# A change to a kernel

A Trainium2 kernel in raw Bass. Each change is traced through the code before it is run; then its result is given, and at the end why.

## The inputs

From the reference program:

~~~python
kernel_name = 'mk_recurrent_d1_jaxref_r4_8a5df0'
~~~

The reference program's inputs, by name, type and shape:

~~~text
L0_attn_hidden_states: float32 [8, 512, 512]
L0_attn_Wqkv_w: float32 [4096, 512]
L0_attn_Wqkv_b: float32 [4096]
L0_attn_lambda_q1: float32 [128]
L0_attn_lambda_k1: float32 [128]
L0_attn_lambda_q2: float32 [128]
L0_attn_lambda_k2: float32 [128]
L0_attn_subln_w: float32 [256]
L0_attn_out_w: float32 [512, 2048]
L0_attn_out_b: float32 [512]
L0_ffn_weight: float32 [512, 512]
L0_ffn_bias: float32 [512]
~~~

## The kernel

This version passes the check below. Parts that the changes do not touch are left out, as marked.

~~~python
import math
from contextlib import ExitStack
import concourse.bass as bass
from concourse import mybir
F32 = mybir.dt.float32
F16 = mybir.dt.float16
BF16 = mybir.dt.bfloat16
I32 = mybir.dt.int32
ALU = mybir.AluOpType
ACT = mybir.ActivationFunctionType
AX = mybir.AxisListType
MAX_REDUCE = bass.bass_isa.ReduceOp.max
P = 128
B, S, HID = 8, 512, 512
NT = S // P
NC = HID // P
G = 4
CH = 4096
D = 128
E = 2 * D
QC, KC, VC = 0, 16, 24
OC = 16
STEPS = 8
NS = G * STEPS
LAYER = 1
LAMBDA_INIT = 0.8 - 0.6 * math.exp(-0.3 * LAYER)
EPS = 1e-5
EXP_MASK = 0x7F800000
X_SCALE = 16.0
# ... lines 30 to 35 stand in the diff
    steps = [[] for _ in range(NS)]
    for g in (1, 2, 3):
        for s in range(STEPS):
            kind, j = PROJ[s]
            steps[(g - 1) * STEPS + s].append((kind, g, j))
# ... lines 41 to 48 stand in the diff
        steps[last + 1] += [("xT", 0, 2), ("xT", 0, 3)]
# ... lines 50 to 56 stand in the diff
assert len(PROLOGUE) % 2 == 0 and FILLS_0 % 2 == 0 and FILLS_B % 2 == 0
HI_B = sum(t[0] in ("q", "k", "xT") for s in schedule(True, True) for t in s)
HI_PRO = sum(t[0] in ("q", "k", "xT") for t in PROLOGUE)
class Part:
    def __init__(self, eng, b, has_prev=True, has_next=True):
        self.b, self.prev, self.next = b, has_prev, has_next
        looped = not isinstance(b, int)
        keep = eng.snap if looped else (lambda v: v)
        self.step0 = keep(b * NS)
        if looped:
            self.fill0 = keep(b * FILLS_B + (len(PROLOGUE) + FILLS_0 - FILLS_B))
        else:
            self.fill0 = len(PROLOGUE) + (FILLS_0 + (b - 1) * FILLS_B if b else 0)
        self.v0 = keep(b * 8 + 2)
        self.hi0 = keep(b * HI_B + HI_PRO)
        self.blk0 = keep(b * NT)
        self.steps = schedule(has_prev, has_next)
        self.order = [t for s in self.steps for t in s]
        self.first = [sum(map(len, self.steps[:s])) for s in range(NS)]
    def fill(self, kind, g, j):
        if kind in ("q", "k", "v") and g == 0 and self is not None:
            return self.fill0 + (PROJ.index((kind, j)) - len(PROJ))
        return self.fill0 + self.order.index((kind, g, j))
def build(nc, x_d, wqkv_d, bqkv_d, lq1_d, lk1_d, lq2_d, lk2_d, sub_d, ow_d, ob_d, fw_d, fb_d, out_d):
# ... lines 81 to 83 left out
    with ctx:
        def sb(name, shape, dt):
            return ctx.enter_context(nc.sbuf_tensor(name, shape, dt))
        def sem(name):
            return ctx.enter_context(nc.semaphore(name))
# ... lines 89 to 99 left out
        xin = sb("xin", [P, NT, HID], F32)
        aq = sb("aq", [P, NT, HID], BF16)
        aqT = sb("aqT", [P, NC, P], BF16)
        gate = sb("gate", [P, NT, HID], F32)
        t1 = sb("t1", [P, HID], F32)
        t2 = sb("t2", [P, HID], F32)
        pp = sb("pp", [P, 2, S], F32)
        pT = sb("pT", [P, 2, S], F16)
        on = sb("on", [P, 2, E], F32)
        junk = sb("junk", [P, E], BF16)
# ... lines 110 to 122 stand in the diff
        bgrp = sb("bgrp", [P, G, 8], F32)
        bound = sb("bound", [P, G, 8], F32)
        scl = sb("scl", [P, G, 8], F32)
        bsc = sb("bsc", [P, G, 8], F32)
        ssc = sb("ssc", [P, 16], F32)
        small = sb("small", [P, 64], F32)
# ... lines 129 to 133 left out
        apart = small[:, 40:41]
# ... lines 135 to 141 left out
        sumsq = sb("sumsq", [P, 1], F32)
        norm = sb("norm", [P, 4], F32)
        stats = sb("stats", [P, 6], F32)
        mv = sb("mv", [P, 2], F32)
        rstd = sb("rstd", [P, 2], F32)
        am = sb("am", [P, 2, 16], F32)
        ps = ctx.enter_context(nc.psum_tensor("ps", [P, 8, 512], F32))
        fbank = [ps[:, 0, :], ps[:, 1, :]]
        sc_ps = ps[:, 2:4, :]
        pT_ps = ps[:, 4, :]
        oT_ps = ps[:, 5, :]
        o_ps = [ps[:, 6, 0:E], ps[:, 7, 0:E]]
# ... lines 154 to 159 left out
        ld_x = sem("ld_x")
        ld_res = sem("ld_res")
        res_free = sem("res_free")
# ... lines 163 to 165 left out
        su_red = sem("su_red")
        su_scale = sem("su_scale")
        su_exp = sem("su_exp")
        su_bT = sem("su_bT")
        su_pe = sem("su_pe")
# ... lines 171 to 176 stand in the diff
        recip_done = sem("recip_done")
        coef_done = sem("coef_done")
        comb_done = sem("comb_done")
        pT_done = sem("pT_done")
        pT_hi = sem("pT_hi")
        pT_lo = sem("pT_lo")
        pv_done = sem("pv_done")
        sq_done = sem("sq_done")
# ... lines 185 to 191 left out
        oT_lo = sem("oT_lo")
        fill_done = sem("fill_done")
        fill_hi = sem("fill_hi")
        fill_free = sem("fill_free")
        v_hi = sem("v_hi")
        v_lo = sem("v_lo")
        tanh_done = sem("tanh_done")
        gate_done = sem("gate_done")
        gated = sem("gated")
        summed = sem("summed")
        stat1 = sem("stat1")
        stat2 = sem("stat2")
        veps = sem("veps")
        rstd_done = sem("rstd_done")
        xn_done = sem("xn_done")
        q_link = sem("q_link")
        q_done = sem("q_done")
        block = ctx.enter_context(nc.Block())
        def wait(eng, s, value):
            if isinstance(value, int) and value <= 0:
                return
            eng.wait_ge(s, value)
        def slot(n):
            base = heads if n < 8 else qkv
            return base[:, (n % 8) * 1024:(n % 8 + 1) * 1024].rearrange("p (a n) -> p a n", a=2)
# ... lines 217 to 225 left out
        def batches(eng, body):
            body(Part(eng, 0, has_prev=False))
            with eng.Fori(1, B - 1) as b:
                body(Part(eng, b))
            body(Part(eng, B - 1, has_next=False))
        @block.sync
        def _(sp):
            sp.dma_start(bnat[0:32, :], bqkv_d.rearrange("(c p) -> c p", p=P)).then_inc(ld_small, 16)
            sp.dma_start(bnat[32:34, :], sub_d.rearrange("(c p) -> c p", p=P)).then_inc(ld_small, 16)
            def load_w(n):
                c = tile_chunk(n)
                sp.dma_start(slot(n), wqkv_d[c * P:(c + 2) * P, :].rearrange("(a p) h -> p a h", p=P))\
# ... lines 238 to 240 left out
            for n, v in enumerate((lq1_d, lk1_d, lq2_d, lk2_d)):
                sp.dma_start(pp[:, 0, n * D:(n + 1) * D], v.partition_broadcast(P)).then_inc(ld_lam, 16)
            sp.dma_start(vbias[:].rearrange("p g e -> p (g e)"),
                         bqkv_d[VC * P:CH].partition_broadcast(P)).then_inc(ld_bias, 16)
            sp.dma_start(obias[:], ob_d.partition_broadcast(P)).then_inc(ld_bias, 16)
            sp.dma_start(fbias[:], fb_d.partition_broadcast(P)).then_inc(ld_bias, 16)
            for n in range(4, 16):
                load_w(n)
            sp.dma_start(gate[:], fw_d.rearrange("(k p) h -> p k h", p=P)).then_inc(ld_fw, 16)
            sp.dma_start(xin[:], x_v[0]).then_inc(ld_x, 16)
            for n in range(8):
                sp.wait_ge(su_req, n // 4 + 2)
                sp.wait_ge(su_pe, 2 * (n + 1))
                nb, half = n // 2, n % 2
                sp.dma_start(slot(n), ow_d[nb * P:(nb + 1) * P, half * 1024:(half + 1) * 1024]
                             .rearrange("p (a n) -> p a n", a=2)).then_inc(ld_ow[n], 16)
            def store(part, k, blk0):
                sp.dma_start(xres[:], x_v[part, :, k, :]).then_inc(ld_res, 16)
# ... lines 259 to 267 stand in the diff
                        store(part.b - 1, k, part.blk0 - NT)
            batches(sp, body)
            for k in range(NT):
                store(B - 1, k, (B - 1) * NT)
            sp.wait_ge(res_free, 16 + 16 * B * NT)
        @block.tensor
        def _(pe):
            mm, tr = nc.tensor.matmul, nc.tensor.transpose
            def split3(out, pairs):
                n = len(pairs)
                for j, ((ah, al), (bh, bl)) in enumerate(pairs):
                    mm(out, ah, bh, start=j == 0, stop=False)
                    mm(out, ah, bl, start=False, stop=False)
                    last = mm(out, al, bh, start=False, stop=j == n - 1)
                return last
            def fill(part, kind, g, j, n, parity):
# ... lines 284 to 290 left out
                elif kind == "v":
# ... lines 292 to 298 left out
                elif kind == "xT":
                    for a in range(NC):
                        last = tr(bank[:, a * P:(a + 1) * P], xin[:, j, a * P:(a + 1) * P], ident[:])
                elif kind == "aT":
                    half = bank.bitcast(BF16)
                    for a in range(NC):
                        last = tr(half[:, a * P:(a + 1) * P], aq[:, j, a * P:(a + 1) * P], identb[:])
                elif kind == "ffn":
                    for a in range(NC):
                        last = mm(bank, aqT[:, a, :], wffn[:, a, :], start=a == 0, stop=a == NC - 1)
# ... lines 309 to 312 left out
                last.then_inc(fill_done, 1)
            def scores(g, s, step):
                i, h = s // 2, s % 2
                w = (i + 1) * P
                wait(pe, exp_done, step)
                for m in range(2):
                    q, k = qT[g % 2], kT[g % 2]
                    tok = slice(i * P, w)
                    out = sc_ps[:, m, 0:w]
# ... lines 322 to 328 stand in the diff
                h = s % 2
                wait(pe, on_done, step + 1)
                for e in range(2):
                    last = tr(oT_ps[:, (2 * h + e) * P:(2 * h + e + 1) * P], on[:, h, e * P:(e + 1) * P], ident[:])
                if h == 1:
                    last.then_inc(oT_done, 1)
            def attend(g, s, step):
                i = s // 2
                wait(pe, pT_hi, step + 1)
                wait(pe, pT_lo, step + 1)
                wait(pe, on_done, step - 1)
                v = vv[g % 2]
                split3(o_ps[s % 2], [((pT[:, 0, k * P:(k + 1) * P], pT[:, 1, k * P:(k + 1) * P]),
                                      (v[:, 0, k, :], v[:, 1, k, :])) for k in range(i + 1)])\
# ... lines 343 to 349 stand in the diff
                pe.wait_ge(ld_w[t], 16)
                for a in range(2):
                    wait(pe, su_free, n - 7)
                    for c in range(NC):
                        last = tr(ps[:, n % 8, c * P:(c + 1) * P], slot(t)[:, a, c * P:(c + 1) * P], ident[:])
                    last.then_inc(su_pe, 1)
                    n += 1
            for k in range(NT):
                pe.wait_ge(q_done, k + 1)
                wait(pe, su_free, n - 7)
                half = ps[:, n % 8, :].bitcast(BF16)
                for c in range(NC):
                    last = tr(half[:, c * P:(c + 1) * P], aq[:, k, c * P:(c + 1) * P], identb[:])
                last.then_inc(su_pe, 1)
                n += 1
            for t in range(8):
                pe.wait_ge(ld_ow[t], 16)
                for a in range(2):
                    wait(pe, su_free, n - 7)
                    for c in range(4):
                        last = tr(ps[:, n % 8, c * P:(c + 1) * P], slot(t)[:, a, c * P:(c + 1) * P], ident[:])
# ... lines 371 to 373 left out
            for n, (kind, g, j) in enumerate(PROLOGUE):
                if kind == "xT":
                    pe.wait_ge(xn_done, j + 1)
                elif n == NT:
                    pe.wait_ge(fill_free, NT)
                fill(None, kind, g, j, n, n % 2)
            pe.wait_ge(fill_free, len(PROLOGUE) - 4)
            scores(0, 0, 0)
            def body(part):
                for s in range(NS):
                    g, r = s // STEPS, s % STEPS
                    step = part.step0 + s
                    if s + 1 < NS or part.next:
                        g1, r1 = (s + 1) // STEPS % G, (s + 1) % STEPS
                        if r1 < 2:
                            nxt = part.fill0 + (len(part.order) - len(PROJ)) if s + 1 == NS else \
                                part.fill("k", g1, 0)
                            if g1 == 0:
                                wait(pe, fill_free, nxt + (4 if r1 == 0 else 6))
                            else:
                                wait(pe, fill_free, part.fill("q", g1, 1 if r1 == 0 else 3) + 1)
                        scores(g1, r1, step + 1)
                    wait(pe, comb_done, step + 1)
                    for k in range(r // 2 + 1):
                        last = tr(pT_ps[:, k * P:(k + 1) * P], pp[:, 0, k * P:(k + 1) * P], ident[:])
                    last.then_inc(pT_done, 1)
                    for a, (kind, gg, j) in enumerate(part.steps[s]):
                        local = part.first[s] + a
                        if kind == "xT":
                            wait(pe, xn_done, part.blk0 + (NT + j + 1))
                        elif kind == "k" and gg == 0 and j == 0:
                            wait(pe, fill_free, part.fill0 + (part.order.index(("xT", 0, NT - 1)) + 1))
                        elif kind == "aT":
# ... lines 407 to 430 stand in the diff
            run = nc.scalar.activation
            act.wait_ge(su_req, 1)
            run(lamv[:, 2:4], lamv[:, 0:2], ACT.Exp).then_inc(su_exp, 1)
            n = 0
            hi = 0
            for t in range(16):
                g, kind = t // 4, t % 4
                act.wait_ge(su_scale, g + 1)
                for a in range(2):
                    act.wait_ge(su_pe, n + 1)
                    c = tile_chunk(t) + a
                    run(wqkv[:, 0, :, c * P:(c + 1) * P], ps[:, n % 8, :].rearrange("p (a n) -> p a n", a=NC),
                        ACT.Copy, scale=scl[:, g, 2 * kind + a:2 * kind + a + 1]).then_inc(su_hi, 1)
                    n += 1
            n += NT
            act.wait_ge(su_scale, G + 1)
            for t in range(8):
                nb, half = t // 2, t % 2
                for a in range(2):
                    act.wait_ge(su_pe, n + 1)
                    v = ps[:, n % 8, :].rearrange("p (c e n) -> p e c n", c=2, e=2)
                    c0 = half * 8 + a * 4
                    w = wout[:, 0, c0:c0 + 4, nb * P:(nb + 1) * P].rearrange("p (c e) n -> p e c n", e=2)
                    for e in range(2):
                        last = run(w[:, e], v[:, e], ACT.Copy, scale=subs[:, e:e + 1])
                    last.then_inc(su_hi, 1)
                    n += 1
            def fill(part, kind, g, j, n, parity, nhi, nv, blk):
                bank = fbank[parity]
                if kind in ("q", "k"):
                    act.wait_ge(fill_done, n + 1)
                    run(dst(kind, g, j, 0), bank, ACT.Identity, bias=bsc[:, g, scol(kind, g, j):scol(kind, g, j) + 1])\
                        .then_inc(fill_hi, 1)
                elif kind == "xT":
                    act.wait_ge(fill_done, n + 1)
                    run(xT[:, 0, :, j * P:(j + 1) * P], bank.rearrange("p (a n) -> p a n", a=NC),
                        ACT.Copy, scale=X_SCALE).then_inc(fill_hi, 1)
                elif kind == "v":
                    act.wait_ge(fill_free, n + 1)
                    run(vv[g % 2][:, 0, 2 * j:2 * j + 2, :], v32[:], ACT.Copy).then_inc(v_hi, 1)
                elif kind == "ffn":
                    act.wait_ge(fill_free, n + 1)
                    run(t2[:], t1[:], ACT.Tanh, scale=0.5).then_inc(tanh_done, 1)
            def exps(g, s, step):
                w = (s // 2 + 1) * P
                wait(act, ebias_done, step + 1)
                for m in range(2):
                    c = 4 * g + 2 * (s % 2) + m
                    last = run(pp[:, m, 0:w], sc_ps[:, m, 0:w], ACT.Exp, bias=ebias[:, m:m + 1],
                               scale=ssc[:, c:c + 1], accum_out=psum_l[:, s % 2, m:m + 1])
                last.then_inc(exp_done, 1)
            def normalised(s, step):
                wait(act, norm_done, step + 1)
                run(on[:, s % 2, :], o_ps[s % 2], ACT.Copy, scale=norm[:, 2:3]).then_inc(on_done, 1)
            def heads_hi(g, i, pair):
                wait(act, oT_done, pair + 1)
                run(oT[:, 0, 4 * g:4 * g + 4, i * P:(i + 1) * P], oT_ps.rearrange("p (c n) -> p c n", c=4), ACT.Copy)\
                    .then_inc(oT_hi, 1)
            for n, (kind, g, j) in enumerate(PROLOGUE):
                fill(None, kind, g, j, n, n % 2, 0, 0, 0)
            exps(0, 0, 0)
            def body(part):
                pair0 = part.step0 // 2 if isinstance(part.step0, int) else act.snap(part.b * (NS // 2))
                for s in range(NS):
                    g, r = s // STEPS, s % STEPS
                    step = part.step0 + s
                    if s or part.prev:
                        normalised((s - 1) % STEPS, step - 1)
                    w = (r // 2 + 1) * P
                    wait(act, pT_done, step + 1)
                    run(pT[:, 0, 0:w], pT_ps[:, 0:w], ACT.Copy, scale=sigma).then_inc(pT_hi, 1)
                    if s + 1 < NS or part.next:
                        exps((s + 1) // STEPS % G, (s + 1) % STEPS, step + 1)
# ... lines 504 to 514 stand in the diff
        @block.vector
        def _(dve):
            ts, tt, stt = nc.vector.tensor_scalar, nc.vector.tensor_tensor, nc.vector.scalar_tensor_tensor
            links = [0]
            def link(ins):
                links[0] += 1
                ins.then_inc(su_link, 1)
                dve.wait_ge(su_link, links[0])
            def power_scale(out, value, power):
# ... lines 524 to 545 stand in the diff
                last = nc.vector.tensor_copy(bgrp[:, :, col:col + c1 // G],
                                             bT[:, c0:c0 + c1].rearrange("p (g c) -> p g c", g=G))
            link(last)
            link(stt(out=babs[:], in0=bgrp[:], scalar=-1.0, in1=bgrp[:], op0=ALU.mult, op1=ALU.max))
            def scan(g):
                for t in range(4 * g, 4 * g + 4):
                    dve.wait_ge(ld_w[t], 16)
                    last = nc.vector.tensor_reduce(out=amax[:, g, 2 * (t % 4):2 * (t % 4) + 2], in_=slot(t),
                                                   axis=AX.X, op=ALU.max, apply_absolute_value=True)
                link(last)
                stt(out=bound[:, g, :], in0=amax[:, g, :], scalar=float(HID), in1=babs[:, g, :],
                    op0=ALU.mult, op1=ALU.add).then_inc(su_req, 1)
            def scales(g):
                dve.wait_ge(su_red, g + 1)
                v6, v7 = amax[:, g, 6:7], amax[:, g, 7:8]
                link(tt(v6, v6, v7, ALU.max))
                link(nc.vector.tensor_copy(v7, v6))
                power_scale(scl[:, g, :], amax[:, g, :], 10)
                ts(bsc[:, g, :], bgrp[:, g, :], X_SCALE, None, ALU.mult)
                for m in range(4):
                    last = tt(ssc[:, 4 * g + m:4 * g + m + 1], scl[:, g, 2 + m:3 + m],
                              scl[:, g, m % 2:m % 2 + 1], ALU.mult)
                link(last)
                tt(bsc[:, g, :], bsc[:, g, :], scl[:, g, :], ALU.mult).then_inc(su_scale, 1)
            def low(t, n):
                g, kind = t // 4, t % 4
                for a in range(2):
                    dve.wait_ge(su_hi, n + a + 1)
                    c = tile_chunk(t) + a
                    stt(out=wqkv[:, 1, :, c * P:(c + 1) * P], in0=ps[:, (n + a) % 8, :].rearrange("p (a n) -> p a n", a=NC),
                        scalar=scl[:, g, 2 * kind + a:2 * kind + a + 1], in1=wqkv[:, 0, :, c * P:(c + 1) * P],
                        op0=ALU.mult, op1=ALU.subtract).then_inc(su_free, 1)
            dve.wait_ge(ld_lam, 64)
            for m in range(2):
                last = tt(pp[:, 1, m * D:(m + 1) * D], pp[:, 0, 2 * m * D:(2 * m + 1) * D],
                          pp[:, 0, (2 * m + 1) * D:(2 * m + 2) * D], ALU.mult)
            link(last)
            nc.vector.tensor_reduce(out=lamv[:, 0:2], in_=pp[:, 1, 0:2 * D].rearrange("p (m d) -> p m d", m=2),
                                    axis=AX.X, op=ALU.add).then_inc(su_req, 1)
            scan(0)
            for g in range(G):
                scales(g)
                if g + 1 < G:
                    scan(g + 1)
# ... lines 590 to 597 stand in the diff
                nc.vector.tensor_copy(wffn[:, :, k * P:(k + 1) * P],
                                      ps[:, n % 8, :].bitcast(BF16)[:, 0:512].rearrange("p (a n) -> p a n", a=NC))\
                    .then_inc(su_free, 1)
            for t in range(8):
                dve.wait_ge(ld_ow[t], 16)
                last = nc.vector.tensor_reduce(out=oamax[:, t:t + 1], in_=slot(t), axis=AX.XY, op=ALU.max,
                                               apply_absolute_value=True)
            link(last)
            nc.vector.tensor_reduce(out=otmp[:, 1:2], in_=bT[:, 32:34], axis=AX.X, op=ALU.max, apply_absolute_value=True)
            nc.vector.tensor_reduce(out=otmp[:, 0:1], in_=oamax[:, 0:8], axis=AX.X, op=ALU.max).then_inc(su_req, 1)
            dve.wait_ge(su_red, G + 1)
            link(tt(otmp[:, 4:5], otmp[:, 2:3], otmp[:, 3:4], ALU.mult))
            power_scale(otmp[:, 5:6], otmp[:, 4:5], 14)
            link(nc.vector.reciprocal(otmp[:, 6:7], otmp[:, 5:6]))
            ts(cout, otmp[:, 6:7], 0.5 / ON_SCALE, None, ALU.mult)
            ts(subs, bT[:, 32:34], otmp[:, 5:6], 1.0 - LAMBDA_INIT, ALU.mult, ALU.mult).then_inc(su_scale, 1)
            dve.wait_ge(su_exp, 1)
            link(tt(lamv[:, 4:5], lamv[:, 2:3], lamv[:, 3:4], ALU.subtract))
            link(ts(lamv[:, 5:6], lamv[:, 4:5], LAMBDA_INIT, None, ALU.add))
            link(ts(neglam, lamv[:, 5:6], -1.0, None, ALU.mult))
            link(tt(lamv[:, 6:7], lamv[:, 5:6], neglam, ALU.max))
            link(ts(lamv[:, 7:8], lamv[:, 6:7], float(S), 1.0, ALU.mult, ALU.add))
            power_scale(sigma, lamv[:, 7:8], 14)
            link(ts(eg, scl[:, :, 6], sigma, None, ALU.mult))
            link(tt(eg, eg, eg, ALU.mult))
            link(ts(eg, eg, EPS * (X_SCALE / ON_SCALE) ** 2, None, ALU.mult))
            link(nc.vector.reciprocal(ssc[:], ssc[:]))
            link(ts(ssc[:], ssc[:], float(D) ** -0.5 / X_SCALE ** 2, None, ALU.mult))
            dve.wait_ge(ld_bias, 48)
            ts(obias[:], obias[:], 0.5, None, ALU.mult)
            for g in range(G):
                last = ts(vbias[:, g, :], vbias[:, g, :], scl[:, g, 6:7], X_SCALE, ALU.mult, ALU.mult)
# ... lines 630 to 632 left out
            for t in range(8):
                nb, half = t // 2, t % 2
                for a in range(2):
                    n = 36 + 2 * t + a
                    dve.wait_ge(su_hi, n - NT + 1)
                    v = ps[:, n % 8, :].rearrange("p (c e n) -> p e c n", c=2, e=2)
                    c0 = half * 8 + a * 4
                    w = [wout[:, part, c0:c0 + 4, nb * P:(nb + 1) * P].rearrange("p (c e) n -> p e c n", e=2)
                         for part in range(2)]
                    for e in range(2):
# ... lines 643 to 660 stand in the diff
                    dve.wait_ge(fill_hi, nhi + 1)
                    c = scol(kind, g, j)
                    stt(out=dst(kind, g, j, 1), in0=bank, scalar=bsc[:, g, c:c + 1], in1=dst(kind, g, j, 0),
                        op0=ALU.add, op1=ALU.subtract).then_inc(fill_free, 1)
                elif kind == "xT":
                    dve.wait_ge(fill_hi, nhi + 1)
                    tok = slice(j * P, (j + 1) * P)
                    stt(out=xT[:, 1, :, tok], in0=bank.rearrange("p (a n) -> p a n", a=NC), scalar=X_SCALE,
                        in1=xT[:, 0, :, tok], op0=ALU.mult, op1=ALU.subtract).then_inc(fill_free, 1)
                elif kind == "v":
                    dve.wait_ge(fill_done, n + 1)
                    wait(dve, v_lo, nv)
                    tt(v32[:], bank.rearrange("p (a e) -> p a e", a=2),
                       vbias[:, g, :].unsqueeze(1).broadcast_to([P, 2, E]), ALU.add).then_inc(fill_free, 1)
                elif kind == "aT":
                    dve.wait_ge(fill_done, n + 1)
                    nc.vector.tensor_copy(aqT[:].rearrange("p a n -> p (a n)"), bank.bitcast(BF16)[:, 0:HID])\
                        .then_inc(fill_free, 1)
                elif kind == "ffn":
                    dve.wait_ge(fill_done, n + 1)
                    tt(t1[:], bank, fbias[:], ALU.add).then_inc(fill_free, 1)
                else:
                    dve.wait_ge(fill_done, n + 1)
                    wait(dve, res_free, nout)
                    stt(out=res[:], in0=bank, scalar=cout, in1=obias[:], op0=ALU.mult, op1=ALU.add)\
                        .then_inc(fill_free, 1)
            def gating(k, part):
                wait(dve, tanh_done, part.blk0 + (k + 1))
                if part.prev:
                    wait(dve, gated, part.blk0)
                stt(out=gate[:, k, :], in0=t2[:], scalar=1.0, in1=t1[:], op0=ALU.add, op1=ALU.mult)\
                    .then_inc(gate_done, 1)
            def maxima(g, s, step):
# ... lines 694 to 699 stand in the diff
                tt(ebias[:], negmax[:], ssc[:, c:c + 2], ALU.mult).then_inc(ebias_done, 1)
            def combine(s, step):
                w = (s // 2 + 1) * P
                l = psum_l[:, s % 2, :]
                wait(dve, exp_done, step + 1)
                nc.vector.reciprocal(coef[:, 0:1], l[:, 1:2]).then_inc(recip_done, 1)
                wait(dve, recip_done, step + 1)
                ts(coef[:, 1:2], l[:, 0:1], coef[:, 0:1], neglam, ALU.mult, ALU.mult).then_inc(coef_done, 1)
                wait(dve, coef_done, step + 1)
                stt(out=pp[:, 0, 0:w], in0=pp[:, 1, 0:w], scalar=coef[:, 1:2], in1=pp[:, 0, 0:w],
                    op0=ALU.mult, op1=ALU.add).then_inc(comb_done, 1)
            def heads_lo(g, i, pair):
                wait(dve, oT_hi, pair + 1)
                tok = slice(i * P, (i + 1) * P)
                tt(oT[:, 1, 4 * g:4 * g + 4, tok], oT_ps.rearrange("p (c n) -> p c n", c=4),
# ... lines 715 to 722 stand in the diff
                nhi += kind != "v"
            maxima(0, 0, 0)
            combine(0, 0)
# ... lines 726 to 732 stand in the diff
                    g, r = s // STEPS, s % STEPS
                    step = part.step0 + s
                    more = s + 1 < NS or part.next
                    if more:
                        maxima((s + 1) // STEPS % G, (s + 1) % STEPS, step + 1)
                    w = (r // 2 + 1) * P
# ... lines 739 to 783 stand in the diff
                pool.wait_ge(su_req, g + 2)
                nc.gpsimd.partition_all_reduce(amax[:, g, :], bound[:, g, :], P, MAX_REDUCE).then_inc(su_red, 1)
            pool.wait_ge(su_req, G + 2)
            nc.gpsimd.partition_all_reduce(otmp[:, 2:4], otmp[:, 0:2], P, MAX_REDUCE).then_inc(su_red, 1)
            def root(n):
                wait(pool, stat2, n + 1)
                pt(rstd[:, 0:1], mv[:, 1:2], eps, ALU.add).then_inc(veps, 1)
                wait(pool, veps, n + 1)
                pt(rstd[:, 1:2], rstd[:, 0:1], minushalf, ALU.pow).then_inc(rstd_done, 1)
            for k in range(NT):
                root(k)
            def v_low(g, j, nv):
                pool.wait_ge(v_hi, nv + 1)
                pt(vv[g % 2][:, 1, 2 * j:2 * j + 2, :], v32[:], vv[g % 2][:, 0, 2 * j:2 * j + 2, :],
                   ALU.subtract).then_inc(v_lo, 1)
            for j in range(2):
                v_low(0, j, j)
            def finish(k, n, free):
                wait(pool, fill_free, free)
                wait(pool, gate_done, n + 1)
                pt(res[:], res[:], gate[:, k, :], ALU.mult).then_inc(gated, 1)
# ... lines 805 to 823 stand in the diff
                    wait(pool, l2_done, step + 1)
                    pt(norm[:, 3:4], norm[:, 0:1], eg[:, g:g + 1], ALU.mult).then_inc(eps_done, 1)
                    wait(pool, eps_done, step + 1)
                    wait(pool, sq_done, step + 1)
                    pt(norm[:, 1:2], norm[:, 3:4], sumsq[:, 0:1], ALU.add).then_inc(var_done, 1)
# ... lines 829 to 836 stand in the diff
        "L0_ffn_weight", "L0_ffn_bias"]
def kernel(**inputs):
    import numpy as _np
    import concourse.bacc as _bacc
    from concourse import mybir as _mybir
# ... lines 842 to 844 left out
    for name in _INS:
        a = _np.ascontiguousarray(inputs[name])
        arrays[f"in_{name}"] = a
        args.append(nc.dram_tensor(f"in_{name}", a.shape, _mybir.dt.from_np(a.dtype), kind="ExternalInput").ap())
    args.append(nc.dram_tensor("out_x", (B, S, HID), F32, kind="ExternalOutput").ap())
# ... lines 850 to 852 left out
~~~

## The check

Each version is built for the chip and then run in the instruction-level simulator with its race detector on. The run must end, and the outputs must be finite and agree with the reference within bounds. A version can fail by a data race, a semaphore race, a deadlock, NaN or inf, wrong values, a read of memory that it has not written, or a refusal by the build. The simulator fills memory that was never written with NaN and refuses most reads of bytes that still belong to an earlier tile. The race detector takes semaphore waits and drains, with what follows from them, as order. Queue order serves between TensorE's matmuls and transposes, except in the row-tile case below; on another engine it does not order a compute instruction's write after an earlier compute instruction's read, whatever the distance. It also counts as data races, when nothing orders them, two engines on one PSUM bank and 32-partition quadrant, reads included; two matmuls from different row tiles of one tiling mode into one bank and quadrant; and two Pool instructions in which different Q7 cores both read or both write the same 16 partitions, the cores being counted from each operand's start partition. A wait on an engine's compute instruction covers its earlier compute instructions. Most reads of SBUF or PSUM bytes last written under another tensor's name are refused, padding included.

## Change 1, to the kernel above

~~~diff
--- before.py
+++ after.py
@@ -30,6 +30,9 @@
 ON_SCALE = 2.0 ** 11
 SQ_SCALE = 2.0 ** -4 / ON_SCALE
 MASKED = -2.0 ** 126
+QUANT = 8
+PREP = 3 + QUANT
+PREP_STEPS = range(10, 24)
 ROUND = 0.75 * 2.0 ** 23
 PROJ = [("k", 0), ("k", 1), ("q", 0), ("q", 1), ("q", 2), ("q", 3), ("v", 0), ("v", 1)]
 def schedule(has_prev, has_next):
@@ -41,8 +44,9 @@
     for k in range(NT):
         if has_prev:
             steps[2 * k + 1].append(("out", 0, k))
-        steps[STEPS + 2 * k].append(("aT", 0, k))
-        steps[STEPS + 2 * k + 1].append(("ffn", 0, k))
+        first = STEPS if has_next else 3 * STEPS
+        steps[first + 2 * k].append(("aT", 0, k))
+        steps[first + 2 * k + 1].append(("ffn", 0, k))
     if has_next:
         last = 3 * STEPS
         steps[last] += [("xT", 0, 0), ("xT", 0, 1)]
@@ -50,7 +54,15 @@
         at = [2, 2, 3, 4, 5, 6, 6, 7]
         for s, (kind, j) in zip(at, PROJ):
             steps[last + s].append((kind, 0, j))
+    else:
+        for k in range(NT - 1):
+            steps[3 * STEPS + 2 * k + 3].append(("last", 0, k))
     return steps
+def prep_share(s, slot):
+    if s not in PREP_STEPS:
+        return range(0)
+    at, slots = 3 * (s - PREP_STEPS[0]) + slot, 3 * len(PREP_STEPS)
+    return range(at * PREP * NT // slots, (at + 1) * PREP * NT // slots)
 PROLOGUE = [("xT", 0, k) for k in range(NT)] + [(kind, 0, j) for kind, j in PROJ]
 FILLS_0 = sum(map(len, schedule(False, True)))
 FILLS_B = sum(map(len, schedule(True, True)))
@@ -110,13 +122,14 @@
         v32 = sb("v32", [P, 2, E], F32)
         res = sb("res", [P, HID], F32)
         xres = sb("xres", [P, HID], F32)
+        q1, q2 = res, xres
         ident = sb("ident", [P, P], F32)
         identb = sb("identb", [P, P], BF16)
-        maskb = sb("maskb", [P, P], BF16)
+        mask = sb("mask", [P, P], F32)
         vbias = sb("vbias", [P, G, E], F32)
         obias = sb("obias", [P, HID], F32)
         fbias = sb("fbias", [P, HID], F32)
-        bnat = sb("bnat", [34, P], F32)
+        bnat = t1[0:34, 0:P]
         bT = sb("bT", [P, 34], F32)
         amax = sb("amax", [P, G, 8], F32)
         babs = sb("babs", [P, G, 8], F32)
@@ -171,6 +184,7 @@
         su_hi = sem("su_hi")
         su_free = sem("su_free")
         scores_done = sem("scores_done")
+        mask_done = sem("mask_done")
         max_done = sem("max_done")
         ebias_done = sem("ebias_done")
         exp_done = sem("exp_done")
@@ -259,9 +273,9 @@
                 wait(sp, summed, blk0 + k + 1)
                 sp.dma_start(out_v[part, :, k, :], res[:]).then_inc(res_free, 16)
             def body(part):
+                wait(sp, fill_done, part.fill0 - len(PROJ))
+                wait(sp, q_done, part.blk0 + (NT + NT))
                 if part.next:
-                    wait(sp, fill_done, part.fill0 - len(PROJ))
-                    wait(sp, q_done, part.blk0 + (NT + NT))
                     sp.dma_start(xin[:], x_v[part.b + 1]).then_inc(ld_x, 16)
                 if part.prev:
                     for k in range(NT):
@@ -322,7 +336,6 @@
                     qh, ql = q[:, 0, 2 * h + m, tok], q[:, 1, 2 * h + m, tok]
                     mm(out, qh, k[:, 0, m, 0:w], start=True, stop=False)
                     mm(out, qh, k[:, 1, m, 0:w], start=False, stop=False)
-                    mm(sc_ps[:, m, i * P:w], identb[:], maskb[:], start=False, stop=False)
                     last = mm(out, ql, k[:, 0, m, 0:w], start=False, stop=True)
                 last.then_inc(scores_done, 1)
             def transpose_o(s, step):
@@ -343,7 +356,7 @@
                     .then_inc(pv_done, 1)
             pe.wait_ge(consts, 6)
             pe.wait_ge(ld_small, 32)
-            tr(ps[:, 7, 0:34], bnat[:, :], ident[0:34, 0:34]).then_inc(su_bT, 1)
+            tr(ps[:, 7, 0:34], bnat, ident[0:34, 0:34]).then_inc(su_bT, 1)
             pe.wait_ge(su_link, 1)
             n = 0
             for t in range(16):
@@ -407,24 +420,26 @@
                             wait(pe, q_done, part.blk0 + (NT + j + 1))
                         elif kind == "ffn":
                             wait(pe, fill_free, part.fill("aT", 0, j) + 1)
+                        elif kind == "last":
+                            wait(pe, oT_lo, part.pair0 + (G - 1) * NT + j + 1)
                         elif kind == "out":
                             wait(pe, oT_lo, part.pair0 - (NT - j - 1))
                         fill(part, kind, gg, j, part.fill0 + local, local % 2)
+                    if r in (0, 4):
+                        wait(pe, v_lo, part.v0 + (2 * g - 2 + (1 if r == 0 else 2)))
+                    attend(g, r, step)
                     if s or part.prev:
                         if r % 2 == 1:
                             wait(pe, oT_lo, part.pair0 + (s - 1) // 2)
                         transpose_o((s - 1) % STEPS, step - 1)
-                    if r in (0, 4):
-                        wait(pe, v_lo, part.v0 + (2 * g - 2 + (1 if r == 0 else 2)))
-                    attend(g, r, step)
             def with_pairs(part):
                 part.pair0 = part.step0 // 2 if isinstance(part.step0, int) else pe.snap(part.b * (NS // 2))
                 body(part)
             batches(pe, with_pairs)
             transpose_o(STEPS - 1, B * NS - 1)
-            for k in range(NT):
+            for k in range(NT - 1, NT):
                 wait(pe, oT_lo, (B - 1) * (NS // 2) + (G - 1) * NT + k + 1)
-                n = len(PROLOGUE) + FILLS_0 + (B - 2) * FILLS_B + len(sum(schedule(True, False), [])) + k
+                n = len(PROLOGUE) + FILLS_0 + (B - 2) * FILLS_B + len(sum(schedule(True, False), []))
                 fill(None, "out", 0, k, n, n % 2)
         @block.scalar
         def _(act):
@@ -504,11 +519,11 @@
                     for a, (kind, gg, j) in enumerate(part.steps[s]):
                         local = part.first[s] + a
                         fill(part, kind, gg, j, part.fill0 + local, local % 2, 0, 0, 0)
+                    wait(act, pv_done, step + 1)
+                    run(junk[:], o_ps[r % 2], ACT.Square, scale=SQ_SCALE, accum_out=sumsq[:, 0:1]).then_inc(sq_done, 1)
                     if (s or part.prev) and s % 2 == 0:
                         before = (s - 1) % NS
                         heads_hi(before // STEPS, before % STEPS // 2, pair0 + (s // 2 - 1))
-                    wait(act, pv_done, step + 1)
-                    run(junk[:], o_ps[r % 2], ACT.Square, scale=SQ_SCALE, accum_out=sumsq[:, 0:1]).then_inc(sq_done, 1)
             batches(act, body)
             normalised(STEPS - 1, B * NS - 1)
             heads_hi(G - 1, NT - 1, B * NS // 2 - 1)
@@ -524,22 +539,32 @@
                 link(ts(value, value, 2.0 ** -30, None, ALU.max))
                 link(ts(value.bitcast(I32), value.bitcast(I32), EXP_MASK, None, ALU.bitwise_and))
                 link(ts(out.bitcast(I32), value.bitcast(I32), -1.0, float((254 + power) << 23), ALU.mult, ALU.add))
-            def quantise(src, out, n):
-                base = n * 6 if isinstance(n, int) else n
-                blk = lambda v: v.rearrange("p (a n) -> p a n", n=32)
+            def quantise(op, src, out, base):
+                def blk(v):
+                    return v.rearrange("p (a n) -> p a n", n=32)
                 pw = am[:, 1, :].unsqueeze(2).broadcast_to([P, 16, 32])
-                def chained(ins, k):
-                    ins.then_inc(q_link, 1)
-                    wait(dve, q_link, base + k)
-                ts(t1[:].bitcast(I32), src.bitcast(I32), EXP_MASK, None, ALU.bitwise_and)
-                chained(nc.vector.tensor_reduce(out=am[:, 0, :], in_=blk(src), axis=AX.X, op=ALU.max,
-                                                apply_absolute_value=True), 1)
-                chained(ts(am[:, 1, :].bitcast(I32), am[:, 0, :].bitcast(I32), EXP_MASK, None, ALU.bitwise_and), 2)
-                chained(stt(out=blk(t1[:]), in0=pw, scalar=0.25, in1=blk(t1[:]), op0=ALU.mult, op1=ALU.max), 3)
-                chained(stt(out=t2[:], in0=t1[:], scalar=ROUND, in1=src, op0=ALU.mult, op1=ALU.add), 4)
-                chained(stt(out=t2[:], in0=t1[:], scalar=-ROUND, in1=t2[:], op0=ALU.mult, op1=ALU.add), 5)
-                chained(stt(out=blk(t2[:]), in0=pw, scalar=1.5, in1=blk(t2[:]), op0=ALU.mult, op1=ALU.min), 6)
-                stt(out=blk(out), in0=pw, scalar=-1.5, in1=blk(t2[:]), op0=ALU.mult, op1=ALU.max).then_inc(q_done, 1)
+                if op:
+                    wait(dve, q_link, base + op)
+                if op == 0:
+                    ins = ts(q1[:].bitcast(I32), src.bitcast(I32), EXP_MASK, None, ALU.bitwise_and)
+                elif op == 1:
+                    ins = nc.vector.tensor_reduce(out=am[:, 0, :], in_=blk(src), axis=AX.X, op=ALU.max,
+                                                  apply_absolute_value=True)
+                elif op == 2:
+                    ins = ts(am[:, 1, :].bitcast(I32), am[:, 0, :].bitcast(I32), EXP_MASK, None, ALU.bitwise_and)
+                elif op == 3:
+                    ins = stt(out=blk(q1[:]), in0=pw, scalar=0.25, in1=blk(q1[:]), op0=ALU.mult, op1=ALU.max)
+                elif op == 4:
+                    ins = stt(out=q2[:], in0=q1[:], scalar=ROUND, in1=src, op0=ALU.mult, op1=ALU.add)
+                elif op == 5:
+                    ins = stt(out=q2[:], in0=q1[:], scalar=-ROUND, in1=q2[:], op0=ALU.mult, op1=ALU.add)
+                elif op == 6:
+                    ins = stt(out=blk(q2[:]), in0=pw, scalar=1.5, in1=blk(q2[:]), op0=ALU.mult, op1=ALU.min)
+                else:
+                    ins = stt(out=blk(out), in0=pw, scalar=-1.5, in1=blk(q2[:]), op0=ALU.mult, op1=ALU.max)
+                    ins.then_inc(q_done, 1)
+                    return
+                ins.then_inc(q_link, 1)
             dve.wait_ge(su_bT, 1)
             link(nc.vector.tensor_copy(bT[:], ps[:, 7, 0:34]))
             for c0, c1, col in ((KC, 8, 0), (QC, 16, 2), (VC, 8, 6)):
@@ -590,8 +615,10 @@
                 for t in range(4 * g, 4 * g + 4):
                     low(t, 2 * t)
             dve.wait_ge(ld_fw, 16)
+            dve.wait_ge(res_free, 16)
             for k in range(NT):
-                quantise(gate[:, k, :], aq[:, k, :], k)
+                for op in range(QUANT):
+                    quantise(op, gate[:, k, :], aq[:, k, :], k * (QUANT - 1))
             for k in range(NT):
                 n = 32 + k
                 dve.wait_ge(su_pe, n + 1)
@@ -643,18 +670,24 @@
                         last = stt(out=w[1][:, e], in0=v[:, e], scalar=subs[:, e:e + 1], in1=w[0][:, e],
                                    op0=ALU.mult, op1=ALU.subtract)
                     last.then_inc(su_free, 1)
-            def statistics(k, n, loaded):
-                if k == 0:
-                    wait(dve, ld_x, loaded)
-                nc.vector.bn_stats(stats[:], xin[:, k, :]).then_inc(stat1, 1)
-                wait(dve, stat1, n + 1)
-                nc.vector.memset(apart, 0.0)
-                nc.vector.bn_aggr(mv[:], stats[:]).then_inc(stat2, 1)
-            def normalise(k, n, qbase):
-                wait(dve, rstd_done, n + 1)
-                ts(xin[:, k, :], xin[:, k, :], mv[:, 0:1], rstd[:, 1:2], ALU.subtract, ALU.mult).then_inc(xn_done, 1)
-                wait(dve, xn_done, n + 1)
-                quantise(xin[:, k, :], aq[:, k, :], qbase)
+            def prepare(k, op, n, loaded, base):
+                if op == 0:
+                    if k == 0:
+                        wait(dve, ld_x, loaded)
+                    nc.vector.bn_stats(stats[:], xin[:, k, :]).then_inc(stat1, 1)
+                elif op == 1:
+                    wait(dve, stat1, n + 1)
+                    nc.vector.memset(apart, 0.0)
+                    nc.vector.bn_aggr(mv[:], stats[:]).then_inc(stat2, 1)
+                elif op == 2:
+                    wait(dve, rstd_done, n + 1)
+                    ts(xin[:, k, :], xin[:, k, :], mv[:, 0:1], rstd[:, 1:2], ALU.subtract, ALU.mult).then_inc(xn_done, 1)
+                else:
+                    if op == 3:
+                        wait(dve, xn_done, n + 1)
+                        if k == 0:
+                            wait(dve, res_free, 16 * (n - NT + 1))
+                    quantise(op - 3, xin[:, k, :], aq[:, k, :], base)
             def fill(kind, g, j, n, parity, nhi, nv, nout):
                 bank = fbank[parity]
                 if kind in ("q", "k"):
@@ -694,6 +727,9 @@
                 w = (s // 2 + 1) * P
                 c = 4 * g + 2 * (s % 2)
                 wait(dve, scores_done, step + 1)
+                diag = sc_ps[:, :, w - P:w]
+                tt(diag, diag, mask[:].unsqueeze(1).broadcast_to([P, 2, P]), ALU.add).then_inc(mask_done, 1)
+                wait(dve, mask_done, step + 1)
                 nc.vector.tensor_reduce(out=negmax[:], in_=sc_ps[:, :, 0:w], axis=AX.X, op=ALU.max, negate=True)\
                     .then_inc(max_done, 1)
                 wait(dve, max_done, step + 1)
@@ -715,8 +751,8 @@
                    oT[:, 0, 4 * g:4 * g + 4, tok], ALU.subtract).then_inc(oT_lo, 1)
             dve.wait_ge(su_pe, 36)
             for k in range(NT):
-                statistics(k, k, 16)
-                normalise(k, k, NT + k)
+                for op in range(PREP):
+                    prepare(k, op, k, 16, (NT + k) * (QUANT - 1))
             nhi = 0
             for n, (kind, g, j) in enumerate(PROLOGUE):
                 fill(kind, g, j, n, n % 2, nhi, j, 0)
@@ -726,7 +762,12 @@
             def body(part):
                 looped = not isinstance(part.b, int)
                 pair0 = dve.snap(part.b * (NS // 2)) if looped else part.b * (NS // 2)
-                quant0 = dve.snap(part.b * (6 * NT) + 12 * NT) if looped else None
+                ql = QUANT - 1
+                quant0 = dve.snap(part.b * (ql * NT) + 2 * ql * NT) if looped else (part.b + 2) * ql * NT
+                def prepare_some(s, slot):
+                    for p in prep_share(s, slot) if part.next else ():
+                        k, op = divmod(p, PREP)
+                        prepare(k, op, part.blk0 + (NT + k), (part.b + 2) * 16, quant0 + ql * k)
                 nhi = nv = 0
                 gates = []
                 for s in range(NS):
@@ -739,45 +780,43 @@
                     wait(dve, pT_hi, step + 1)
                     stt(out=pT[:, 1, 0:w], in0=pT_ps[:, 0:w], scalar=sigma, in1=pT[:, 0, 0:w],
                         op0=ALU.mult, op1=ALU.subtract).then_inc(pT_lo, 1)
+                    if s % 2 == 1 and (s > 2 or part.prev):
+                        before = (s - 3) % NS
+                        heads_lo(before // STEPS, before % STEPS // 2, pair0 + ((s - 1) // 2 - 1))
+                    prepare_some(s, 0)
                     if more:
                         combine((s + 1) % STEPS, step + 1)
+                    prepare_some(s, 1)
                     for k in gates:
                         gating(k, part)
                     gates = []
                     for a, (kind, gg, j) in enumerate(part.steps[s]):
                         local = part.first[s] + a
-                        nout = part.b * (16 * NT) + 16 * (j - NT + 1)
+                        nout = part.b * (16 * NT) + 16 * (j + 1 - (0 if kind == "last" else NT))
                         fill(kind, gg, j, part.fill0 + local, local % 2, part.hi0 + nhi,
                              part.v0 + nv, nout)
                         nhi += kind in ("q", "k", "xT")
                         nv += kind == "v"
                         if kind == "ffn":
                             gates.append(j)
-                    if (s or part.prev) and s % 2 == 0:
-                        before = (s - 1) % NS
-                        heads_lo(before // STEPS, before % STEPS // 2, pair0 + (s // 2 - 1))
-                    if part.next and g == 2:
-                        k = r // 2
-                        if r % 2 == 0:
-                            statistics(k, part.blk0 + (NT + k), (part.b + 2) * 16)
-                        else:
-                            normalise(k, part.blk0 + (NT + k),
-                                      quant0 + 6 * k if looped else part.b * NT + 2 * NT + k)
+                    prepare_some(s, 2)
+                for k in gates:
+                    gating(k, part)
             batches(dve, body)
             heads_lo(G - 1, NT - 1, B * NS // 2 - 1)
-            for k in range(NT):
-                n = len(PROLOGUE) + FILLS_0 + (B - 2) * FILLS_B + len(sum(schedule(True, False), [])) + k
+            for k in range(NT - 1, NT):
+                n = len(PROLOGUE) + FILLS_0 + (B - 2) * FILLS_B + len(sum(schedule(True, False), []))
                 fill("out", 0, k, n, n % 2, 0, 0, 16 * ((B - 1) * NT + k + 1))
         @block.gpsimd
         def _(pool):
             pt = nc.gpsimd.tensor_tensor
-            for m in (ident, identb, maskb):
+            for m in (ident, identb, mask):
                 nc.gpsimd.memset(m[:], 0.0).then_inc(consts, 1)
             pool.wait_ge(consts, 3)
             for m in (ident, identb):
                 nc.gpsimd.affine_select(out=m[:], in_=m[:], compare_op=ALU.not_equal, fill=1.0, base=0,
                                         pattern=[[-1, P]], channel_multiplier=1).then_inc(consts, 1)
-            nc.gpsimd.affine_select(out=maskb[:], in_=maskb[:], compare_op=ALU.is_ge, fill=MASKED, base=0,
+            nc.gpsimd.affine_select(out=mask[:], in_=mask[:], compare_op=ALU.is_ge, fill=MASKED, base=0,
                                     pattern=[[-1, P]], channel_multiplier=1).then_inc(consts, 1)
             nc.gpsimd.memset(res[:], 0.0).then_inc(res_free, 16)
             for g in range(G):
@@ -805,19 +844,25 @@
                 wait(pool, gated, n + 1)
                 wait(pool, ld_res, (n + 1) * 16)
                 pt(res[:], res[:], xres[:], ALU.add).then_inc(summed, 1)
+            def roots(part, s, slots):
+                for k in range(NT):
+                    if part.next and PREP * k + 1 in [p for slot in slots for p in prep_share(s, slot)]:
+                        root(part.blk0 + (NT + k))
             def body(part):
                 nv = 0
                 for s in range(NS):
                     g, r = s // STEPS, s % STEPS
                     step = part.step0 + s
+                    roots(part, s, (0, 1))
                     for a, (kind, gg, j) in enumerate(part.steps[s]):
                         if kind == "v":
                             v_low(gg, j, part.v0 + nv)
                             nv += 1
                         elif kind == "out":
                             finish(j, part.blk0 + (j - NT), part.fill0 + (part.first[s] + a + 1))
-                    if part.next and g == 2 and r % 2 == 0:
-                        root(part.blk0 + (NT + r // 2))
+                        elif kind == "last":
+                            finish(j, part.blk0 + j, part.fill0 + (part.first[s] + a + 1))
+                    roots(part, s, (2,))
                     wait(pool, exp_done, step + 1)
                     l1 = psum_l[:, r % 2, 0:1]
                     pt(norm[:, 0:1], l1, l1, ALU.mult).then_inc(l2_done, 1)
@@ -829,8 +874,8 @@
                     wait(pool, var_done, step + 1)
                     pt(norm[:, 2:3], norm[:, 1:2], minushalf, ALU.pow).then_inc(norm_done, 1)
             batches(pool, body)
-            for k in range(NT):
-                n = len(PROLOGUE) + FILLS_0 + (B - 2) * FILLS_B + len(sum(schedule(True, False), [])) + k
+            for k in range(NT - 1, NT):
+                n = len(PROLOGUE) + FILLS_0 + (B - 2) * FILLS_B + len(sum(schedule(True, False), []))
                 finish(k, (B - 1) * NT + k, n + 1)
 _INS = ["L0_attn_hidden_states", "L0_attn_Wqkv_w", "L0_attn_Wqkv_b", "L0_attn_lambda_q1", "L0_attn_lambda_k1",
         "L0_attn_lambda_q2", "L0_attn_lambda_k2", "L0_attn_subln_w", "L0_attn_out_w", "L0_attn_out_b",
~~~

### Trace

1. The hunks, in order.
- Constants `QUANT=8`, `PREP=11`, `PREP_STEPS` 10..23.
- `schedule`: the last batch moves `aT`/`ffn` to steps 24..31 and gains `last` fills at steps 27, 29, 31.
- `prep_share`: 44 ops over 42 slots.
- Buffers: `q1, q2` alias `res, xres`; `mask` is fp32; `bnat` is a view of `t1`.
- New semaphore `mask_done`.
- SP: the `fill_done` and `q_done` waits become unconditional.
- PE: the mask matmul goes; `bnat` is passed whole; `last` waits on `oT_lo`; `attend` precedes `transpose_o`; one tail fill remains.
- ACT: `heads_hi` follows the Square.
- DVE: `quantise` and `prepare` run op by op with 7 `q_link` increments per block; new `res_free` waits; mask add on PSUM banks 2 and 3; `heads_lo` at odd steps; `nout`; trailing `gating`.
- Pool: `mask` setup, `roots`, `finish` for `last`, one tail `finish`.

2. Does `q_link` add up? Ops 0..6 increment, op 7 increments `q_done`. The bases are `7k` for the weights (0..21), `7(4+k)` for the prologue (28..49), and `quant0 = 28b+56` for batch b (56 at b=0, 224 at b=6). Each equals 7 times the blocks finished. Op 0 has no wait and writes `q1`, whose last reader, op 5, was waited on by op 6. Op 2 rewrites `am[:,1]` and op 4 rewrites `q2`, both read by the previous op 7. Each first waits on a later DVE instruction, which covers op 7.

3. Does the alias on `res` collide with the output path? In setup, `dve.wait_ge(res_free, 16)` covers the Pool memset. In the prologue `16*(0-4+1) = -48` is skipped, and no store has been issued yet. In batch b, op 3 at k=0 has `n = 4b+4` and waits `16*(4b+1)`: 16 at b=0, 80 at b=1, 400 at b=6. That is the memset plus all 4b stores. Each store follows `summed`, which follows Pool's accesses to `res` and its read of `xres`. No further store can be in flight, because the next needs an `out` fill that DVE issues later. The first `out` fill of batch b+1 writes `res` after op 6 has waited on op 5.

4. Does the `xres` load overwrite `q2`? `store` issues `sp.dma_start(xres[:], ...)` with no wait of its own. `wait(sp, q_done, part.blk0 + (NT + NT))` precedes it: 12 at b=1, 36 at b=7. `q_done` reaches 4b+8 with op 7 of the last block prepared in batch b-1 (4+4+28 = 36 in total). The wait now also covers b=7. The tail stores follow in SP order, with no quantise left. `q2` is written by op 4 before any read.

5. When is `aq` rewritten? Slot `at` holds p=at up to 19, slot 20 holds 20 and 21, then p=at+1, and slot 41 holds 42 and 43. The `aq[:,k]` writes (p=10, 21, 32, 43) fall at steps 13, 16, 20, 23. PE reads block k at step 8+2k (8..14), and DVE's `aT` fill has waited `fill_done` for that read before each write. All `xn_done` increments land before the `xT` fills at step 24.

6. Can `roots` lock up? `bn_aggr` is p=1, 12, 23, 34, at step 10 slot 1, 14 slot 0, 17 slot 1, 21 slot 0. Pool therefore runs `root` at the head of steps 10, 14, 17, 21 and waits `stat2`. To reach those slots DVE needs `pT_hi`, and for slot 1 also `exp_done`, from ACT's same step. ACT needs `norm_done` of step s-1 only, which Pool has already issued. At steps 17 and 21 `heads_lo` needs PE's step s-1, whose `v_lo` comes from earlier Pool steps. DVE's next slot waits `rstd_done`, which needs nothing beyond `stat2`. `mv`, `stats` and `rstd` reuse is chained through `rstd_done`, `xn_done` and `stat2`. No cycle forms.

7. Bank 5 and `oT_lo`. PE finishes pair i at step 2i+2 (`oT_done`), ACT reads it after the Square at 2i+2, and DVE reads it at 2i+3 under `wait(dve, oT_hi, pair + 1)`. At s=3 this is pair 0; at s=31 pair 14; pair 15 runs at s=1 of the next batch or in the tail. PE at odd s waits `pair0+(s-1)//2` before overwriting the bank, which is exactly that step's `heads_lo`. DVE issues it after `pT_lo` and before its fills, so it needs nothing that PE issues after the wait. `out` j at step 2j+1 needs `pair0-3+j`; at j=3, step 7, this was reached at step 1.

8. `attend` before `transpose_o`. `attend` keeps `wait(pe, on_done, step - 1)` for `o_ps`. ACT's `normalised(step-1)` overwrites the `on` half read by the transpose at PE step-2. It waits `norm_done`, which follows `sq_done` and `pv_done` of step-1, a later PE instruction. The overwrite is ordered.

9. The mask add. `tt(diag, diag, mask...)` has one PSUM input and an fp32 PSUM output; the Trainium skill, "PSUM — Partial Sum Buffer", allows one PSUM tensor input and requires 4-byte writes. It follows `scores_done`, the reduce follows `mask_done`, and the Exp follows `ebias_done`. The next `scores` waits `exp_done` and opens each bank with `start=True` over `0:w`, so the DVE write leaves no stale sum. `mask` is ready through `pe.wait_ge(consts, 6)`, inherited via `scores_done`. The added value -2^126 is unchanged, and the removed matmul carried no wait.

10. The last batch. `last` j at step 27+2j waits `oT_lo` at `pair0+13+j`, the increment of pair 12+j, made by DVE at that same step before its fills. `gating` j runs at step 26+2j, and j=3 after the loop. Pool's `finish` needs `gate_done` 29+j and finds it. `nout` is `448+16(j+1)`: 464 is the memset plus 28 stores. The tail uses `16*32`, and its index n directly follows the last `local`, with the same parity since `fill0` is even. `t1` is rewritten only after the `aT` fill that follows `gating` has been waited on by PE. The PE `fill` branch that serves `out` and `last` is left out.

11. `bnat` and space. The DMAs write `t1[0:34, 0:128]` under the name `t1`; PE reads it after `ld_small`. The first `ffn` write of `t1` follows a later `fill_done`. SBUF changes by +256 and -512 bytes per partition.

12. Weighing. No fault was met: counts agree, no wait cycle forms, and the arithmetic of `quantise` is unchanged. The riskiest new access is the `xres` load over `q2`, closed by `wait(sp, q_done, part.blk0 + (NT + NT))`, with the reverse direction closed by `wait(dve, res_free, 16 * (n - NT + 1))`. The forecast is a pass.

Verdict before the run: it passes the check (chance of passing: 82 in 100).

### Result

The version passed the check.

## Why change 1 passed

A near version failed with a data race:

~~~text
RaceCondition: Single-core race (core 0)
WRITE(t1) without proper synchronization with prior op READ(t1) which is DVE instruction #2884, but this WRITE is only synchronized with DVE instructions through #2882.
Prior Instruction I-9649 : DVE TensorScalarPtr wait:S[gated]>=28 out=[dt.float32@gate_set:[[2048, 128], [1, 512]]] in=[dt.float32@t2_set:[[512, 128], [1, 512]], 1, dt.float32@t1_set:[[512, 128], [1, 512]]] op0=AluOpType.add reverse0=False op1=AluOpType.mult reverse1=False apply_transpose=False is_tensor_scalar_addr=False is_scalar_tensor_tensor=True is_tensor_tensor_scan=False negate_second_output=False  update:S[gate_done]++1
[cut]
~~~

From that version to this one:

~~~diff
--- before.py
+++ after.py
@@ -45,8 +45,7 @@
         if has_prev:
             steps[2 * k + 1].append(("out", 0, k))
-        a = (STEPS + 2 * k) if has_next else 3 * STEPS + (0, 1, 2, 4)[k]
-        f = (STEPS + 2 * k + 1) if has_next else 3 * STEPS + (1, 2, 4, 6)[k]
-        steps[a].append(("aT", 0, k))
-        steps[f].insert(0, ("ffn", 0, k))
+        first = STEPS if has_next else 3 * STEPS
+        steps[first + 2 * k].append(("aT", 0, k))
+        steps[first + 2 * k + 1].append(("ffn", 0, k))
     if has_next:
         last = 3 * STEPS
@@ -802,4 +801,6 @@
                             gates.append(j)
                     prepare_some(s, 2)
+                for k in gates:
+                    gating(k, part)
             batches(dve, body)
             heads_lo(G - 1, NT - 1, B * NS // 2 - 1)
~~~

The tightest place was `t1`: `gating` reads it on VectorE, and the next `ffn` fill rewrites it on VectorE with `dve.wait_ge(fill_done, n + 1)` alone. The deciding rule comes from the check and the message: queue order there does not order a write after an earlier read, while a wait on a later compute instruction covers earlier compute ones. The Trainium skill, "VectorE: DVE Perf Modes", measures the read-after-write case only.

The spacing `first + 2 * k` and `first + 2 * k + 1` keeps it right. In the last batch `gating` j runs at step 26+2j, the `aT` copy of block j+1 follows it in that step, and PE's `wait(pe, fill_free, part.fill("aT", 0, j) + 1)` carries the order to the `ffn` write one step later. The passing kernel had the same chain from step 8.

The near version put `aT` 1 at step 25 and `ffn` 1 first in step 26, directly behind `gating` 0. I-9649 is a `gating` read with `gated>=28`, which is `blk0` of batch 7. The writer is cut from the message; it is likely the `ffn` 1 fill. Cover through #2882 fits `wait(dve, coef_done, step + 1)`, two instructions before #2884. The pass settles nothing about the chip (not run).

The trace in hindsight. Step 10 decided it with one sentence: "`t1` is rewritten only after the `aT` fill that follows `gating` has been waited on by PE". Step 12 nevertheless ranked the `xres` load as riskiest; the near version broke at `t1`.

Step 6 is false as worded: "ACT needs `norm_done` of step s-1 only". ACT also waits `pT_done` and `ebias_done`; `norm_done` is its only direct wait on Pool, so the finding of no cycle stands. The counts in steps 2 to 11 recompute correctly.

Step 10 rested on the left-out PE `fill` branch for `out` and `last`; the pass settles that doubt for the simulator.

To carry over. When a change moves fills between steps of a schedule, find for each shared scratch buffer the wait chain or drain between its reader and its next writer on the same non-TensorE engine, and for a wait chain check that the compute instruction carrying the increment is still the reader itself or one issued after it.
